# A change to a kernel

A Trainium2 kernel in raw Bass. Each change is traced through the code before it is run; then its result is given, and at the end why.

## The inputs

From the reference program:

~~~python
kernel_name = 'mk_vit_tower_d1_tok_img512_r4_0ab9c4'
~~~

The reference program's inputs, by name, type and shape:

~~~text
x: float32 [128, 3, 224, 224]
L0_tok_W: float32 [128, 2352]
L0_tok_b: float32 [128]
L0_tok_class_token: float32 [1, 128]
L0_tok_pos_embed: float32 [65, 128]
L0_attn_W_c: float32 [256, 128]
L0_ffn_ln_in_g: float32 [128]
L0_ffn_ln_in_b: float32 [128]
L0_ffn_router_w: float32 [128, 16]
L0_ffn_router_b: float32 [16]
L0_ffn_ew1: float32 [16, 128, 512]
L0_ffn_eb1: float32 [16, 512]
L0_ffn_ew2: float32 [16, 512, 128]
L0_ffn_eb2: float32 [16, 128]
L0_ffn_sw1: float32 [128, 256]
L0_ffn_sb1: float32 [256]
L0_ffn_sw2: float32 [256, 128]
L0_ffn_sb2: float32 [128]
L0_ffn_ff_ln_g: float32 [128]
L0_ffn_ff_ln_b: float32 [128]
L0_ffn_ff_w1: float32 [128, 512]
L0_ffn_ff_b1: float32 [512]
L0_ffn_ff_w2: float32 [512, 128]
L0_ffn_ff_b2: float32 [128]
~~~

## The kernel

This version passes the check below. Parts that the changes do not touch are left out, as marked.

~~~python
from contextlib import ExitStack
import numpy as np
import concourse.bass as bass
from concourse import mybir
F32 = mybir.dt.float32
F32R = mybir.dt.float32r
BF16 = mybir.dt.bfloat16
U32 = mybir.dt.uint32
I32 = mybir.dt.int32
ALU = mybir.AluOpType
ACT = mybir.ActivationFunctionType
AX = mybir.AxisListType
P = 128
D = 128
BATCH, CH, IMG, PATCH = 128, 3, 224, 28
NP = IMG // PATCH
SEQ = NP * NP
KROWS = CH * PATCH
# ... lines 19 to 21 left out
GTOK = GT * P
GIMG = GTOK // SEQ
GROUPS = PATCH_TILES // GT
TOKENS = TILES * P
E, DH, DS = 16, 512, 256
EC, SC = DH // P, DS // P
TOPK = 2
TEMP = 0.7
SHARED = 0.25
EPS = 1e-5
EROWS = 256
EH = EROWS // P
CAP = -(-TOKENS // EROWS) * EROWS + EROWS
# ... lines 35 to 44 stand in the diff
V_EB1, V_EB2 = 0, E * EC
V_SB1 = V_EB2 + E
V_SB2 = V_SB1 + SC
V_FB1 = V_SB2 + 1
V_FB2 = V_FB1 + EC
V_LG, V_LB, V_FG, V_FB, V_TB = V_FB2 + 1, V_FB2 + 2, V_FB2 + 3, V_FB2 + 4, V_FB2 + 5
V_END = V_TB + 1
def constants():
    c = np.zeros((P, C_END), np.float32)
    c[:, C_ID:C_ID + P] = np.eye(P)
    row = np.arange(P) % SEQ
    c[:, C_MASK:C_MASK + SEQ] = np.arange(SEQ)[None] < row[:, None]
# ... lines 57 to 64 left out
def build(nc, consts, x, tok_w, tok_b, cls_tok, pos, w_c, ln_g, ln_b, r_w, r_b, ew1, eb1, ew2, eb2,
          sw1, sb1, sw2, sb2, f_g, f_b, fw1, fb1, fw2, fb2, out):
    with ExitStack() as ctx:
        def sb(name, shape, dt=F32):
            return ctx.enter_context(nc.sbuf_tensor(name, shape, dt))
        def sem(name):
            return ctx.enter_context(nc.semaphore(name))
        def dram(name, shape, dt=F32):
            return nc.dram_tensor(name, shape, dt, kind="Internal").ap()
        z_rows = dram("z_rows", [ZROWS, D])
        y_rows = dram("y_rows", [EXPERT_TILES * EROWS, D])
        r_dram = dram("r_dram", [P, TILES, D])
        ht_dram = dram("ht_dram", [P, TILES, P])
        cst = sb("cst", [P, C_END])
        ident = cst[:, C_ID:C_ID + P]
        mask = cst[:, C_MASK:C_MASK + SEQ]
        iota = cst[:, C_IOTA:C_IOTA + E]
        pref = sb("pref", [P, P], BF16)
        ones = sb("ones", [P, P], BF16)
        neghalf = sb("neghalf", [P, 2 * GT])
        spare = sb("spare", [P, 1])
# ... lines 86 to 92 stand in the diff
        hcls = sb("hcls", [P, D])
        vcls = sb("vcls", [P, D])
        pos_all = sb("pos_all", [P, TILES * TOPK])
        w_all = sb("w_all", [P, TILES * TOPK])
        base = sb("base", [P, E])
        XCOLS = GIMG * NP * IMG
        XZ = XCOLS // 4
# ... lines 100 to 106 stand in the diff
            assert carved[0] <= 2 * XCOLS
            return region[:, carved[0] - n:carved[0]]
        W = EC * P
        w1b = [carve(W) for _ in range(4)]
        w2b = [carve(W).rearrange("p (c d) -> p c d", c=EC) for _ in range(4)]
        zin = [carve(EH * D).rearrange("p (h d) -> p h d", h=EH) for _ in range(4)]
        h2T = [carve(EROWS) for _ in range(2)]
        ehT = [carve(EC * EROWS).rearrange("p (c r) -> p c r", c=EC) for _ in range(2)]
        eyT = [carve(EROWS) for _ in range(2)]
        yout = [carve(EH * D).rearrange("p (h d) -> p h d", h=EH) for _ in range(2)]
        sw1_t = carve(DS)
        sw2_t = carve(SC * D).rearrange("p (c d) -> p c d", c=SC)
        fw1_t = carve(DH)
        fw2_t = carve(EC * D).rearrange("p (c d) -> p c d", c=EC)
        gat = [carve(GT * TOPK * D).rearrange("p (t k d) -> p t k d", t=GT, k=TOPK) for _ in range(2)]
        shs = carve(SC * GTOK).rearrange("p (c r) -> p c r", c=SC)
        shF = carve(GTOK)
        moe = carve(GT * D).rearrange("p (t d) -> p t d", t=GT)
        z4 = carve(GT * D).rearrange("p (t d) -> p t d", t=GT)
# ... lines 126 to 129 left out
        r_res = carve(TILES * D)
# ... lines 131 to 133 left out
        xf = sb("xf", [P, SLOTS * 2 * GTOK])
        xpair = [xf[:, u * 2 * GTOK:(u + 1) * 2 * GTOK].rearrange("p (t j) -> p t j", j=2) for u in range(SLOTS)]
# ... lines 136 to 139 left out
        def tm(name):
            return sb(name, [P, GT, D])
# ... lines 142 to 147 left out
        xs = sb("xs", [P, GIMG, SEQ])
# ... lines 149 to 197 left out
        zeros = sb("zeros", [P, EH * D])
        zsrc = zeros[:, :].rearrange("p (h d) -> p h d", h=EH)
        bank = [ctx.enter_context(nc.psum_tensor(f"bank{i}", [P, 512], F32)) for i in range(8)]
        def tiles_of(b, w=D):
            return bank[b][:, 0:GT * w].rearrange("p (t d) -> p t d", t=GT)
        pa = bank[0]
        t1, t2, s_ps, t3 = tiles_of(2), bank[3], tiles_of(1), bank[5]
        c_ps, w_ps, t4, t5 = bank[2], bank[3], tiles_of(4), bank[5]
        l_ps = bank[6][:, 0:GT * E].rearrange("p (t e) -> p t e", t=GT)
        p_ps = bank[7][:, 0:(GT + 1) * E].rearrange("p (t e) -> p t e", t=GT + 1)
        w_laid, pads_zeroed = sem("w_laid"), sem("pads_zeroed")
        ld_id, ld_const, ld_w = sem("ld_id"), sem("ld_const"), sem("ld_w")
        memset_done, dve_setup = sem("memset_done"), sem("dve_setup")
# ... lines 211 to 217 stand in the diff
        var1_ready, rstd1_ready, xh_ready, vp_ready = sem("var1_ready"), sem("rstd1_ready"), sem("xh_ready"), sem("vp_ready")
        t2_done, xT_ready, s_done, smax_ready = sem("t2_done"), sem("xT_ready"), sem("s_done"), sem("smax_ready")
        e_ready, a_ready, t3_done, aT_ready = sem("e_ready"), sem("a_ready"), sem("t3_done"), sem("aT_ready")
        c_done, cT_ready, w_done, th_ready = sem("c_done"), sem("cT_ready"), sem("w_done"), sem("th_ready")
        t4_done, var2_ready, rstd2_ready, z_ready = sem("t4_done"), sem("var2_ready"), sem("rstd2_ready"), sem("z_ready")
        r_ready, t5_done, hT_ready, l_done = sem("r_ready"), sem("t5_done"), sem("hT_ready"), sem("l_done")
        rs_ready = sem("rs_ready")
        gate_ready, gexp_ready, m2_ready, p_done, pos_ready = (
            sem("gate_ready"), sem("gexp_ready"), sem("m2_ready"), sem("p_done"), sem("pos_ready"))
        dve_step = sem("dve_step")
        r_free, hT_free = sem("r_free"), sem("hT_free")
        z_free = [sem(f"z_free{u}") for u in range(2)]
# ... lines 230 to 255 left out
        DVE_STEPS, DVE_STEPS3 = A_STEPS + R_STEPS, 3
        def bc(ap, shape):
            return ap.to_broadcast(shape)
        def groups(eng, first, last, body):
            assert (last - first) % 2 == 0
            with eng.Fori(0, (last - first) // 2) as i:
                for j in range(first, first + 2):
                    body(i * 2 + j, j % 2, i + j // 2)
        def one(body, g):
            body(g, g % 2, g // 2)
        def plain(eng):
            eng.sem_inc(wait_carried, 1)
# ... lines 268 to 274 stand in the diff
            if i >= SLOTS:
                eng.wait_ge(xpair_used, g * PAIRS + (i + 1 - SLOTS))
            elif not (isinstance(g, int) and g == 0):
                eng.wait_ge(xpair_used, (g - 1) * PAIRS + (max(range(i, PAIRS, SLOTS)) + 1))
        def zero_tails(eng, first):
            eng.wait_ge(tail_ready, 1)
            with eng.Fori(0, E // 8) as e:
                rows = [eng.value_load(tail[0:1, bass.ds(e * 4 + (first + n), 1)], min_val=0, max_val=ZROWS - EROWS)
                        for n in range(4)]
                for row in rows:
                    eng.dma_start(z_rows[bass.ds(row, EROWS)].rearrange("(h p) d -> p h d", p=P), zsrc)\
                       .then_inc(tails_zeroed, 16)
        block = ctx.enter_context(nc.Block())
        @block.sync
        def _(sp):
            def load_x(g, k):
                for b in range(GIMG):
                    dst = xb[k][0:KROWS].rearrange("p (b n w) -> p b n w", b=GIMG, n=NP)[:, b]
                    for c in range(CH):
                        src = x[bass.ds(g * GIMG + b, 1), c].rearrange("o (n y) w -> y (o n) w", y=PATCH)
                        sp.dma_start(dst[c:KROWS:CH], src).then_inc(x_loaded[k], 16)
            def reload_x(g, k):
                sp.wait_ge(xpair_used, (g - 1) * PAIRS)
                load_x(g, k)
            def stores(r, k, h, nt=GT):
                tile = r * GT - GT if nt == GT else PATCH_TILES
                sp.wait_ge(hT_ready, r + 1)
                sp.dma_start(ht_dram[:, bass.ds(tile, nt)],
                             hT[:, 0:nt * P].rearrange("p (t c) -> p t c", t=nt)).then_inc(hT_free, 16)
                sp.wait_ge(r_ready, r + 1)
# ... lines 305 to 314 stand in the diff
            def step(g, k, h):
                reload_x(g + 2, k)
                stores(g, k, h)
            reload_x(2, 0)
            stores(0, 0, 0, 1)
            groups(sp, 1, GROUPS - 3, step)
            one(step, GROUPS - 3)
            one(stores, GROUPS - 2)
            one(stores, GROUPS - 1)
            one(stores, GROUPS)
            zero_tails(sp, 0)
            def expert_weights(j, n):
# ... lines 327 to 342 left out
            sp.wait_ge(xpair_used, GROUPS * PAIRS)
            sp.wait_ge(tab_ready, 1)
            expert_weights(0, 0)
            rows = [first_row(j) for j in range(4)]
# ... lines 347 to 350 left out
            expert_rows(0, 0, rows[0])
            for j in range(1, 4):
                expert_rows(j, j, rows[j])
# ... lines 354 to 356 left out
            for dst, src in ((sw1_t, sw1), (sw2_t, sw2.rearrange("(c p) d -> p c d", p=P)), (fw1_t, fw1),
                             (fw2_t, fw2.rearrange("(c p) d -> p c d", p=P))):
                sp.dma_start(dst, src).then_inc(w3_loaded, 16)
# ... lines 360 to 366 left out
            sp.dma_start(r_res[:, PATCH_TILES * D:], r_dram[:, PATCH_TILES]).then_inc(r_loaded, 16)
# ... lines 368 to 374 left out
            def store_out(q, nt=GT):
                sp.wait_ge(out_ready, q + 2)
                res = r_res.rearrange("p (t d) -> p t d", d=D)
                for t in range(nt):
                    if nt == GT:
                        dst = out[bass.ds(q * GIMG + 2 * t, 2), 1:SEQ + 1]
                    else:
                        dst = out[:, 0]
                    sp.dma_start(dst, res[:, bass.ds(q * GT + t, 1)].rearrange("p o d -> p (o d)"))\
# ... lines 384 to 398 left out
        def _(act):
            loads = [(vecs[V_EB1:V_EB2], eb1.rearrange("e (c p) -> (e c) p", p=P)),
                     (vecs[V_EB2:V_SB1], eb2), (vecs[V_SB1:V_SB2], sb1.rearrange("(c p) -> c p", p=P)),
                     (vecs[V_SB2:V_FB1], sb2.unsqueeze(0)), (vecs[V_FB1:V_FB2], fb1.rearrange("(c p) -> c p", p=P)),
                     (vecs[V_FB2:V_LG], fb2.unsqueeze(0)), (vecs[V_LG:V_LB], ln_g.unsqueeze(0)),
                     (vecs[V_LB:V_FG], ln_b.unsqueeze(0)), (vecs[V_FG:V_FB], f_g.unsqueeze(0)),
                     (vecs[V_FB:V_TB], f_b.unsqueeze(0)), (vecs[V_TB:V_END], tok_b.unsqueeze(0)),
                     (pos_t[0:SEQ], pos[1:SEQ + 1]), (pos_t[SEQ:P], pos[1:SEQ + 1]),
                     (hcls[:, :], cls_tok[0].partition_broadcast(P)), (pos0, pos[0].partition_broadcast(P)),
                     (wc[:, :, :], w_c.rearrange("(k f) o -> f k o", k=2)), (rw[:, :], r_w),
                     (rb[:, :], r_b.partition_broadcast(P))]
            assert len(loads) == N_LOADS
# ... lines 411 to 421 stand in the diff
            act.wait_ge(setup_t, 2)
            act.activation(xclsT, bank[7][:, P:2 * P], ACT.Copy).then_inc(xclsT_ready, 1)
# ... lines 424 to 435 stand in the diff
            def take_x(g):
                act.wait_ge(t2_done, g + 1)
                act.activation(xT, t2[:, :], ACT.Copy)
                act.activation(xs[:, :, 0:SEQ - 1], t2[:, :].rearrange("p (i s) -> p i s", s=SEQ)[:, :, 0:SEQ - 1],
                               ACT.Copy).then_inc(xT_ready, 1)
            def take_z(g, k, h, nt=GT):
                if not (isinstance(g, int) and g == 0):
                    act.wait_ge(hT_free, g * 16)
                act.wait_ge(t5_done, g + 1)
                act.activation(hT[:, 0:nt * P], t5[:, 0:nt * P], ACT.Identity, scale=col(V_LG), bias=col(V_LB))\
                   .then_inc(hT_ready, 1)
            def take_r(g, k, h, nt=GT):
                if not (isinstance(g, int) and g == 0):
# ... lines 449 to 459 left out
            def take_a(g):
                act.wait_ge(t3_done, g + 1)
                act.activation(aT[:, :], t3[:, :], ACT.Copy).then_inc(aT_ready, 1)
            def take_c(g):
                act.wait_ge(c_done, g + 1)
                act.activation(cT[:, :], c_ps[:, :], ACT.Copy).then_inc(cT_ready, 1)
            def take_w(g, nt=GT):
                act.wait_ge(w_done, g + 1)
                act.activation(th[:, 0:nt * P], w_ps[:, 0:nt * P], ACT.Tanh, scale=0.5).then_inc(th_ready, 1)
            def body(g, k, h, ahead=2, nt=GT):
                def high(lo, hi):
                    if ahead:
                        copy_act(g + 1, 1 - k, h + k, lo, hi)
# ... lines 473 to 491 stand in the diff
                high_next(2, 3)
                take_w(g + 1)
                high_next(3, 4)
            take_w(0, 1)
            copy_act(0, 0, 0, 0, PAIRS)
            copy_act(1, 1, 0, 0, 1)
            take_patch(0)
            copy_act(1, 1, 0, 1, 4)
            body(0, 0, 0, nt=1)
            groups(act, 1, GROUPS - 3, body)
            one(body, GROUPS - 3)
            body(GROUPS - 2, 0, GROUPS // 2 - 1, ahead=1)
            body(GROUPS - 1, 1, GROUPS // 2 - 1, ahead=0)
# ... lines 505 to 508 left out
            def take_in(j, n):
                act.wait_ge(h2l_ready, j - 1) if n > 1 else None
                act.wait_ge(tin_done, j + 1)
                act.activation(h2T[n % 2], bank[0][:, 0:EROWS], ACT.Identity, scale=col(V_LG), bias=col(V_LB))\
                   .then_inc(h2T_ready, 1)
            def silus(j, n, ahead=True):
                ex = act.value_load(ejc[0:1, bass.ds(j, 1)], min_val=0, max_val=E - 1)
                bias = [cols[:, bass.ds(ex * EC + c, 1)] for c in range(EC)]
                for c in range(EC):
                    if c == 2 and ahead:
                        take_in(j + 1, n + 1)
                    act.wait_ge(up_done, j * EC + c + 1)
                    act.activation(ehT[n % 2][:, c], bank[1 + c][:, 0:EROWS], ACT.Silu, bias=bias[c])\
# ... lines 522 to 532 left out
            for j in range(EXPERT_TILES - 4, EXPERT_TILES):
                silus(j, j, ahead=j + 1 < EXPERT_TILES)
            def silu3(n, b, dst, bias, w):
                act.wait_ge(u_done, n + 1)
                act.activation(dst[:, 0:w], bank[b][:, 0:w], ACT.Silu, bias=bias).then_inc(u_used, 1)
# ... lines 538 to 540 left out
            def sh_out(q, nt=GT):
                act.wait_ge(shd_done, q + 1)
                act.activation(shF[:, 0:nt * P], bank[3][:, 0:nt * P], ACT.Identity, scale=SHARED, bias=sb2q[:, 0:1])\
                   .then_inc(shF_ready, 1)
            def z_in(q, nt=GT):
                act.wait_ge(tz_done, q + 1)
                act.activation(h4T[:, 0:nt * P], bank[5][:, 0:nt * P], ACT.Identity, scale=col(V_FG), bias=col(V_FB))
                act.activation(h4h[:, 0:nt * P], bank[5][:, 0:nt * P], ACT.Identity, scale=col(V_FG), bias=col(V_FB))\
# ... lines 549 to 552 left out
            def ff_out(q, nt=GT):
                act.wait_ge(ffd_done, q + 1)
                act.activation(oF[:, 0:nt * P], bank[4][:, 0:nt * P], ACT.Identity, bias=col(V_FB2)).then_inc(oF_ready, 1)
            def ht_high(q, k, h, nt=GT):
                act.wait_ge(ht_loaded[k], h * 16 + 16)
                act.activation(hth[:, 0:nt * P], ht3[k][:, 0:nt * P], ACT.Copy).then_inc(hth_ready, 1)
# ... lines 559 to 585 left out
        def _(pool):
            pool.memset(neghalf[:, :], -0.5).then_inc(memset_done, 1)
            def rstd(var_ready, n, dst, var, ready):
                pool.wait_ge(var_ready, n)
                pool.tensor_tensor(dst, var, neghalf[:, 0:var.shape[1]], ALU.pow).then_inc(ready, 1)
            pool.wait_ge(memset_done, 2)
            for u in range(2):
                at = E * CAP + u * EROWS
                pool.dma_start(z_rows[at:at + EROWS].rearrange("(h p) d -> p h d", p=P), zsrc).then_inc(z_free[u], 16)
# ... lines 595 to 618 left out
            pool.tensor_tensor(past, past, bc(dsh[:, :].unsqueeze(1), [P, TILES * TOPK, E]), ALU.mult)\
# ... lines 620 to 632 left out
            def gather(q, k, s, nt=GT):
                if s == 0:
                    pool.wait_ge(idx_ready, q + 1)
                if not (isinstance(q, int) and q < 2):
# ... lines 637 to 655 left out
            gather(2, 0, 0)
            step3(0, 0, 0)
            groups(pool, 1, GROUPS - 3, step3)
            step3(GROUPS - 3, 1, GROUPS // 2 - 2, a=1)
            step3(GROUPS - 2, 0, GROUPS // 2 - 1, b=1, a=0)
            step3(GROUPS - 1, 1, GROUPS // 2 - 1, b=0, a=0)
        @block.vector
        def _(dve):
            dve.memset(ones[:, :], 1.0)
            dve.memset(a_bd[:, :, :], 0.0)
            dve.memset(zeros[:, :], 0.0)
            dve.memset(one_e[:, :], 1.0)
# ... lines 668 to 679 stand in the diff
            def link(ins):
                n[0] += 1
                ins.then_inc(dve_setup, 1)
            def settle():
                dve.wait_ge(dve_setup, n[0])
            link(dve.tensor_copy(pref[:, :], cst[:, C_PREF:C_PREF + P]))
            link(dve.tensor_copy(base[:, :], cst[:, C_BASE:C_BASE + E]))
            link(dve.tensor_tensor(hcls[:, :], hcls[:, :], pos0, ALU.mult))
            settle()
            link(dve.bn_stats(st[:, 0], hcls[:, :]))
            settle()
            link(dve.bn_aggr(mv[:, 0], st[:, 0]))
# ... lines 692 to 701 left out
            def stats(src, nt, st, mv, link, settle):
                for t in range(nt):
                    ins = dve.bn_stats(st[:, t], src(t))
                settle(link(ins))
                plain(dve)
                for t in range(nt):
                    ins = dve.bn_aggr(mv[:, t], st[:, t])
                settle(link(ins))
            def normalise(dst, src, mv, scale, nt):
                for t in range(nt):
                    ins = dve.tensor_scalar(dst[:, t], src[:, t], mv[:, t, 0:1], scale[:, t:t + 1],
                                            ALU.subtract, ALU.mult)
                return ins
            mask3 = bc(mask.unsqueeze(1), [P, GT, SEQ])
            def attend_norm(g, k, link, settle):
# ... lines 717 to 729 stand in the diff
                slot = r * nk - nk if nt == GT else PATCH_TILES * TOPK
                def link(ins):
                    m[0] += 1
                    ins.then_inc(dve_step, 1)
# ... lines 734 to 753 stand in the diff
                src = h[1 - k][:, 0:nt] if nt == GT else hcls[:, :].unsqueeze(1)
                settle(link(dve.scalar_tensor_tensor(out=h2[:, 0:nt], in0=t4[:, 0:nt], scalar=0.5, in1=src,
                                                     op0=ALU.mult, op1=ALU.add)))
                stats(lambda t: h2[:, t], nt, st2, mv2, link, settle)
                dve.tensor_scalar(var2[:, 0:nt], mv2[:, 0:nt, 1], EPS, None, ALU.add)
                dve.tensor_scalar(var2[:, GT:GT + nt], mv2[:, 0:nt, 1], 1.0 + EPS, EPS * EPS, ALU.mult, ALU.add)\
                   .then_inc(var2_ready, 1)
                if attn:
                    dve.wait_ge(s_done, r + 1)
                    for i in range(2):
                        q = slice(i * SEQ, (i + 1) * SEQ)
                        ins = dve.tensor_tensor(s_t[q], s_ps[q, :, q], mask3[q], ALU.mult)
                    settle(link(ins))
# ... lines 767 to 773 stand in the diff
                                             in1=bc(vcls[:, :].unsqueeze(1), [P, GT, D]), op0=ALU.mult,
                                             op1=ALU.add).then_inc(vp_ready, 1)
                    dve.wait_ge(e_ready, r + 1)
                    settle(link(dve.tensor_reduce(sm[:, :], s_t[:, :, :], AX.X, ALU.add)))
                    link(dve.tensor_tensor(s_t[:, :, :], s_t[:, :, :], mask3, ALU.mult))
                    settle(link(dve.reciprocal(rsm[:, :], sm[:, :])))
                    for i in range(2):
# ... lines 781 to 794 stand in the diff
                for t in range(nt):
                    ins = dve.max(m8[:, t], lg[:, t])
                settle(link(ins))
                plain(dve)
                for t in range(nt):
                    ins = dve.max_index(i8[:, t], m8[:, t], lg[:, t])
                i8_step = link(ins)
                top = m8[:, 0:nt, 0:1]
                dve.tensor_tensor(d18[:, 0:nt, 0:E], lg[:, 0:nt], bc(top, [P, nt, E]), ALU.subtract)
                dve.tensor_tensor(d18[:, 0:nt, E:E + TOPK], m8[:, 0:nt, 0:TOPK], bc(top, [P, nt, TOPK]),
                                  ALU.subtract).then_inc(gate_ready, 1)
                settle(i8_step)
                settle(link(dve.tensor_copy(i2[:, 0:nk].rearrange("p (t k) -> p t k", k=TOPK), i8[:, 0:nt, 0:TOPK])))
                settle(link(dve.tensor_tensor(oh[:, 0:nk], bc(iota.unsqueeze(1), [P, nk, E]),
# ... lines 809 to 815 stand in the diff
                base4 = bc(base[:, :].unsqueeze(1), [P, nt, E])
                for s in range(TOPK):
                    ins = dve.tensor_tensor(pp[:, 0:nt, s], p_ps[:, 0:nt], base4, ALU.add)
                pp_step = link(ins)
                settle(gsm_step)
                gsm_step = link(dve.reciprocal(rgsm[:, 0:nt], gsm[:, 0:nt]))
                settle(pp_step)
# ... lines 823 to 829 stand in the diff
                settle(pp_step)
# ... lines 831 to 842 stand in the diff
            body(GROUPS - 2, 0, GROUPS // 2 - 1, ahead=1)
            body(GROUPS - 1, 1, GROUPS // 2 - 1, ahead=0)
            body(GROUPS, 0, GROUPS // 2, attn=False, ahead=0)
            dve.wait_ge(dve_step, GROUPS * DVE_STEPS + R_STEPS)
            dve.tensor_copy(tail[:, :], base[0:1, :]).then_inc(tail_ready, 1)
            n[0] = 0
            def tlink(ins):
                n[0] += 1
                ins.then_inc(tab_step, 1)
                dve.wait_ge(tab_step, n[0])
            ebase = cst[:, C_BASE:C_BASE + E]
            tlink(dve.tensor_tensor(cnt[:, :], base[:, :], ebase, ALU.subtract))
# ... lines 855 to 868 left out
            tlink(dve.tensor_scalar(ejc[:, :], bank[6][0:1, 0:EXPERT_TILES], float(E - 1), None, ALU.min))
            dve.tensor_copy(rowj[:, :], bank[6][0:1, P:P + EXPERT_TILES]).then_inc(tab_ready, 1)
            grid = [P, TILES * TOPK, E]
            dve.tensor_tensor(past, bc(pos_all[:, :].unsqueeze(2), grid), bc(ebase.unsqueeze(1), grid), ALU.is_ge)\
               .then_inc(past_ready, 1)
            dve.wait_ge(tab_ready, 1)
            def down_bias(j, n):
# ... lines 876 to 878 left out
                dve.tensor_scalar(eyT[n % 2], bank[5 + n % 2][:, 0:EROWS], bias, None, ALU.add).then_inc(eyT_ready, 1)
            def rows_out(j, n, h_):
                if n > 1:
                    dve.wait_ge(y_free[n % 2], h_ * 16)
                dve.wait_ge(tout_done, j + 1)
                dve.tensor_copy(yout[n % 2], bank[7][:, 0:EROWS].rearrange("p (h d) -> p h d", h=EH)).then_inc(yout_ready, 1)
# ... lines 885 to 896 left out
            def step2(j, n, q=0):
                static = isinstance(j, int)
# ... lines 899 to 915 left out
            for w, high, low in ((fw1_t, fw1h, fw1l), (sw1_t, sw1h, sw1l)):
                tlink(dve.tensor_copy(high, w))
                dve.tensor_tensor(low, w, high, ALU.subtract).then_inc(fw_parts, 1)
# ... lines 919 to 932 left out
            def mix0(q, k, h_, nt=GT):
                dve.wait_ge(gathered[0][k], h_ * (16 * GT) + 16 * nt)
                dve.wait_ge(tsh_done, q + 1)
                if not (isinstance(q, int) and q == 0):
                    dve.wait_ge(z4_ready, q)
                add_rows(q, k, 0, nt, mix0_done)
            def step_of(q, at):
                dve.wait_ge(dve_step3, q * DVE_STEPS3 + at)
            def mix1(q, k, h_, nt=GT):
                dve.wait_ge(gathered[1][k], h_ * (16 * GT) + 16 * nt)
# ... lines 943 to 949 left out
            def norm(q, nt=GT):
# ... lines 951 to 957 left out
                res = r_res[:, bass.ds(q * GTOK, nt * D)].rearrange("p (t d) -> p t d", t=nt)
# ... lines 959 to 962 left out
            def z_out(q, nt=GT):
                dve.wait_ge(rstd4_ready, q + 1)
                if not (isinstance(q, int) and q == 0):
# ... lines 966 to 968 left out
            def out3(q, nt=GT):
                dve.wait_ge(tout3_done, q + 1)
                res = r_res[:, bass.ds(q * GTOK, nt * D)].rearrange("p (t d) -> p t d", t=nt)
# ... lines 972 to 975 left out
            def step3(q, k, h_, out=GT, m1=GT, m2=GT, m3=GT, sh3=GT):
# ... lines 977 to 986 left out
                if m2:
                    mix0(q + 2, k, h_ + 1, m2)
                    mix1(q + 2, k, h_ + 1, m2)
# ... lines 990 to 1007 left out
            mix0(1, 1, 0)
            mix1(1, 1, 0)
            mix_stats(1)
            step3(0, 0, 0, out=0)
            groups(dve, 1, GROUPS - 3, step3)
            step3(GROUPS - 3, 1, GROUPS // 2 - 2, m3=1, sh3=1)
            step3(GROUPS - 2, 0, GROUPS // 2 - 1, m2=1, m3=0, sh3=0)
            step3(GROUPS - 1, 1, GROUPS // 2 - 1, m1=1, m2=0, m3=0, sh3=0)
            step3(GROUPS, 0, GROUPS // 2, m1=0, m2=0, m3=0, sh3=0)
            out3(GROUPS, 1)
        @block.tensor
# ... lines 1019 to 1040 stand in the diff
                    ins = pe.transpose(dst(t), src(t), ident)
                ins.then_inc(done, 1)
            def scores(g):
                pe.wait_ge(xT_ready, g + 1)
                for t in range(GT):
                    ins = pe.matmul(s_ps[:, t], xT[:, t * P:(t + 1) * P],
                                    xs[:, 2 * t:2 * t + 2].rearrange("p i s -> p (i s)"), start=True, stop=True)
                ins.then_inc(s_done, 1)
            def context(g):
                pe.wait_ge(vp_ready, g + 1)
                pe.wait_ge(aT_ready, g + 1)
                for t in range(GT):
# ... lines 1053 to 1077 left out
            def body(g, k, h, ahead=True, nt=GT):
                def patches(lo, hi):
                    if ahead:
                        patch(g + 1, lo, hi)
                pe.wait_ge(hF_ready, g + 1)
                transposes(lambda t: t1[:, t], lambda t: hF[:, t * P:(t + 1) * P], GT, t1_done)
                patches(0, 1)
                t_th(g, nt)
                patches(1, 3)
                pe.wait_ge(xh_ready, g + 1)
                transposes(lambda t: t2[:, t * P:(t + 1) * P], lambda t: xh[:, t], GT, t2_done)
                patches(3, 4)
                scores(g)
                patches(4, 7)
                pe.wait_ge(a_ready, g + 1)
                transposes(lambda t: t3[:, t * P:(t + 1) * P], lambda t: a_bd[:, t], GT, t3_done)
                patches(7, 8)
                context(g)
# ... lines 1096 to 1104 stand in the diff
            pe.wait_ge(ld_const, 16 * N_LOADS)
            pe.transpose(bank[7][:, 0:V_END], vecs, ident[0:V_END, 0:V_END]).then_inc(setup_t, 1)
            pe.wait_ge(cols_ready, 1)
# ... lines 1108 to 1114 stand in the diff
            patch(0, 0, PAIRS)
            body(0, 0, 0, nt=1)
            groups(pe, 1, GROUPS - 1, body)
            body(GROUPS - 1, 1, GROUPS // 2 - 1, ahead=False)
            t_th(GROUPS)
            t_zz(GROUPS, 0)
            gates(GROUPS, 0)
            ranks(GROUPS)
            pe.wait_ge(ejt_ready, 1)
            for c in range(2):
                ins = pe.transpose(bank[6][0:1, c * P:(c + 1) * P], ejt[:, c:c + 1], ident)
            ins.then_inc(tej_done, 1)
            def t_in(j, n, h):
# ... lines 1128 to 1130 left out
                for i in range(EH):
                    ins = pe.transpose(bank[0][:, i * P:(i + 1) * P], zin[n % 4][:, i], ident)
                ins.then_inc(tin_done, 1)
            def t_out(j, n):
# ... lines 1135 to 1137 left out
                for i in range(EH):
                    ins = pe.transpose(bank[7][:, i * P:(i + 1) * P], eyT[n % 2][:, i * P:(i + 1) * P], ident)
                ins.then_inc(tout_done, 1)
            def up(j, n, h):
# ... lines 1142 to 1144 left out
                for c in range(EC):
                    if n > 0:
                        pe.wait_ge(eh_ready, j * EC + (c + 1 - EC))
                    for i, (w, v) in enumerate(terms):
                        ins = pe.matmul(bank[1 + c][:, 0:EROWS], w[n % 2][:, c * P:(c + 1) * P], v[n % 2],
                                        start=i == 0, stop=i == len(terms) - 1)
                    ins.then_inc(up_done, 1)
            def down(j, n, h):
                pe.wait_ge(w2_loaded[n % 4], h * 16 + 16)
                for c in range(EC):
                    pe.wait_ge(eh_ready, j * EC + c + 1)
                    ins = pe.matmul(bank[5 + n % 2][:, 0:EROWS], w2b[n % 4][:, c], ehT[n % 2][:, c],
                                    start=c == 0, stop=c == EC - 1)
                ins.then_inc(down_done, 1)
            def step2(j, n, h, first=0):
                if not (isinstance(j, int) and j + 1 >= EXPERT_TILES):
                    t_in(j + 1, n + 1, h + (n % 4 + 1) // 4)
                if not (isinstance(j, int) and j >= EXPERT_TILES):
                    up(j, n, h)
                if n - 2 >= first:
                    t_out(j - 2, n - 2)
                if n - 1 >= first and not (isinstance(j, int) and j > EXPERT_TILES):
# ... lines 1167 to 1175 left out
            def in_parts(dst, c, terms, nt):
                for i, (w, v) in enumerate(terms):
                    ins = pe.matmul(dst, w[:, c * P:(c + 1) * P], v[:, 0:nt * P], start=i == 0, stop=i == len(terms) - 1)
                ins.then_inc(u_done, 1)
            def sh_up(q, n, nt=GT):
                pe.wait_ge(htl_ready, q + 1)
                for c in range(SC):
                    if not (isinstance(n, int) and n + c < 3):
                        pe.wait_ge(u_used, n + c - 2)
                    in_parts(bank[(4 + c) % 3][:, 0:nt * P], c, ((sw1h, hth), (sw1h, htl), (sw1l, hth)), nt)
            def sh_down(q, n, nt=GT):
                pe.wait_ge(u_used, n)
                for c in range(SC):
                    ins = pe.matmul(bank[3][:, 0:nt * P], sw2_t[:, c], shs[:, c, 0:nt * P], start=c == 0, stop=c == SC - 1)
                ins.then_inc(shd_done, 1)
            def t_sh(q, nt=GT):
                pe.wait_ge(shF_ready, q + 1)
                transposes(lambda t: bank[6][:, t * P:(t + 1) * P], lambda t: shF[:, t * P:(t + 1) * P], nt, tsh_done)
            def t_z(q, nt=GT):
                pe.wait_ge(z4_ready, q + 1)
                transposes(lambda t: bank[5][:, t * P:(t + 1) * P], lambda t: z4[:, t], nt, tz_done)
            def ff_up(q, n, nt=GT):
                pe.wait_ge(h4l_ready, q + 1)
                for c in range(EC):
                    if c > 1:
                        pe.wait_ge(u_used, n + (c - 3))
                    in_parts(bank[FF_BANK[c]][:, 0:nt * P], c, ((fw1h, h4h), (fw1h, h4l), (fw1l, h4h)), nt)
            def ff_down(q, n, nt, sh2, z1):
                for c in range(EC):
                    pe.wait_ge(u_used, n + c + 1)
                    ins = pe.matmul(bank[4][:, 0:nt * P], fw2_t[:, c], ffs[:, c, 0:nt * P], start=c == 0, stop=c == EC - 1)
# ... lines 1207 to 1212 left out
            def t_out3(q, nt=GT):
                pe.wait_ge(oF_ready, q + 1)
                pe.wait_ge(out_ready, q + 1)
                transposes(lambda t: bank[7][:, t * P:(t + 1) * P], lambda t: oF[:, t * P:(t + 1) * P], nt, tout3_done)
# ... lines 1217 to 1248 left out
def kernel(**inputs):
# ... lines 1250 to 1257 left out
    for name, a in arrays.items():
        args.append(nc.dram_tensor(name, a.shape, _mybir.dt.from_np(a.dtype), kind="ExternalInput").ap())
    out = nc.dram_tensor("out_0", (BATCH, SEQ + 1, D), _mybir.dt.float32, kind="ExternalOutput").ap()
# ... lines 1261 to 1263 left out
~~~

## The check

Each version is built for the chip and then run in the instruction-level simulator with its race detector on. The run must end, and the outputs must be finite and agree with the reference within bounds. A version can fail by a data race, a semaphore race, a deadlock, NaN or inf, wrong values, a read of memory that it has not written, or a refusal by the build. The simulator fills memory that was never written with NaN and refuses most reads of bytes that still belong to an earlier tile.

## Change 1, to the kernel above

~~~diff
--- before.py
+++ after.py
@@ -35,10 +35,14 @@
 EXPERT_TILES = (TOKENS * TOPK + E * (EROWS - 1)) // EROWS
 SPARE_TILES = EXPERT_TILES - TOKENS * TOPK // EROWS
 ZROWS = E * CAP + SPARE_TILES * EROWS
-PAIRS = PATCH // 2
+MAIN = 21
+BLOCKS = ((0, 32), (32, 64), (64, KROWS))
+EXTRA = PATCH - MAIN
+W_TILES = -(-MAIN // 4)
+FOURTH = 96
+assert MAIN == len(BLOCKS) * EXTRA
+PAIRS = -(-MAIN // 2)
 SLOTS = 5
-BY_DVE = (2,5,8,11,)
-BY_ACT = tuple(i for i in range(PAIRS) if i not in BY_DVE)
 N_LOADS = 18
 C_ID, C_MASK, C_CLS, C_KEEP, C_IOTA, C_PREF, C_BASE, C_TILE = 0, 128, 192, 193, 194, 210, 338, 354
 C_END = C_TILE + 1
@@ -86,7 +90,7 @@
         cols = sb("cols", [P, V_END])
         sb2q = sb("sb2q", [P, 1])
         pos_t = sb("pos_t", [P, D])
-        wp = sb("wp", [P, PATCH, D])
+        wp = sb("wp", [P, MAIN, D])
         wc = sb("wc", [P, 2, D])
         rw = sb("rw", [P, E])
         rb = sb("rb", [P, E])
@@ -100,7 +104,8 @@
         region = sb("region", [P, 2 * XCOLS])
         xb = [region[:, u * XCOLS:(u + 1) * XCOLS] for u in range(2)]
         wnat = region[:, XCOLS:XCOLS + CH * PATCH * PATCH].rearrange("h (c y x) -> h c y x", c=CH, y=PATCH)
-        wlaid = region[:, XCOLS + CH * PATCH * PATCH:XCOLS + 2 * CH * PATCH * PATCH].rearrange("h (y c x) -> h y c x", c=CH, x=PATCH)
+        wlaid = region[:, XCOLS + CH * PATCH * PATCH:XCOLS + CH * PATCH * PATCH + P * MAIN]\
+            .rearrange("h (r s) -> h r s", s=MAIN)
         carved = [0]
         def carve(n):
             carved[0] += n
@@ -211,7 +216,8 @@
         cls_var, cls_rstd, xcls_ready = sem("cls_var"), sem("cls_rstd"), sem("xcls_ready")
         setup_t, wp_t = sem("setup_t"), sem("wp_t")
         cols_ready, xclsT_ready = sem("cols_ready"), sem("xclsT_ready")
-        xact_ready, xdve_ready, xpair_used = sem("xact_ready"), sem("xdve_ready"), sem("xpair_used")
+        xact_ready, block_moved, xpair_used = sem("xact_ready"), sem("block_moved"), sem("xpair_used")
+        gap_zeroed = [sem(f"gap_zeroed{u}") for u in range(2)]
         wp_ready = sem("wp_ready")
         x_loaded = [sem(f"x_loaded{u}") for u in range(2)]
         hF_ready, t1_done, h_ready = sem("hF_ready"), sem("t1_done"), sem("h_ready")
@@ -268,7 +274,11 @@
         def col(n):
             return cols[:, n:n + 1]
         def pixels(k, i):
-            return xb[k][0:KROWS].rearrange("p (t x) -> p t x", x=PATCH)[:, :, 2 * i:2 * i + 2]
+            return xb[k].rearrange("p (t x) -> p t x", x=PATCH)[:, :, 2 * i:min(2 * i + 2, MAIN)]
+        def block_parts(k, n):
+            lo, hi = BLOCKS[n]
+            buf = xb[k].rearrange("p (t x) -> p t x", x=PATCH)
+            return buf[FOURTH:FOURTH + hi - lo, :, n * EXTRA:(n + 1) * EXTRA], buf[lo:hi, :, MAIN:PATCH]
         def pair_of(i):
             return xpair[i % SLOTS]
         def wait_slot(eng, g, i):
@@ -305,10 +315,17 @@
                 sp.dma_start(r_dram[:, bass.ds(tile, nt)], rr[:, 0:nt]).then_inc(r_free, 16)
             sp.dma_start(cst[:, :], consts).then_inc(ld_id, 16)
             sp.dma_start(wnat, tok_w.rearrange("h (c y x) -> h c y x", c=CH, y=PATCH)).then_inc(ld_w, 16)
+            def zero_gaps(k):
+                for lo, hi in ((KROWS, FOURTH), (FOURTH + BLOCKS[-1][1] - BLOCKS[-1][0], P)):
+                    n = zeros.shape[1]
+                    dst = xb[k][lo:hi].rearrange("p (r c) -> p r c", c=n)
+                    sp.dma_start(dst, zeros[lo:hi, :].unsqueeze(1).to_broadcast([hi - lo, XCOLS // n, n])).then_inc(gap_zeroed[k], 16)
             load_x(0, 0)
-            sp.wait_ge(wp_t, PATCH // 4)
+            sp.wait_ge(memset_done, 2)
+            zero_gaps(0)
+            sp.wait_ge(wp_t, W_TILES)
+            zero_gaps(1)
             load_x(1, 1)
-            sp.wait_ge(memset_done, 2)
             for s in range(2, SPARE_TILES):
                 at = E * CAP + s * EROWS
                 sp.dma_start(z_rows[at:at + EROWS].rearrange("(h p) d -> p h d", p=P), zsrc).then_inc(spare_zeroed, 16)
@@ -411,11 +428,13 @@
             for dst, src in loads:
                 act.dma_start(dst, src).then_inc(ld_const, 16)
             act.wait_ge(ld_w, 16)
-            act.activation(wlaid[:, :, CH - 1], wnat[:, CH - 1], ACT.Copy).then_inc(w_laid, 1)
-            act.wait_ge(pads_zeroed, 2)
-            for b in range(PATCH // 4):
+            act.wait_ge(pads_zeroed, 1)
+            for c in range(1, CH):
+                act.activation(wlaid[:, c:KROWS:CH], wnat[:, c, :, 0:MAIN], ACT.Copy).then_inc(w_laid, 1)
+            for b in range(W_TILES):
+                n = min(4, MAIN - 4 * b)
                 act.wait_ge(wp_t, b + 1)
-                act.activation(wp[0:KROWS, 4 * b:4 * b + 4].rearrange("p x h -> p (x h)"), bank[b][0:KROWS, :], ACT.Copy)\
+                act.activation(wp[:, 4 * b:4 * b + n].rearrange("p x h -> p (x h)"), bank[b][:, 0:n * P], ACT.Copy)\
                    .then_inc(wp_ready, 1)
             act.wait_ge(setup_t, 1)
             act.activation(cols[:, :], bank[7][:, 0:V_END], ACT.Copy).then_inc(cols_ready, 1)
@@ -424,12 +443,12 @@
             act.activation(xs[:, :, SEQ - 1], bank[7][:, P:P + GIMG], ACT.Copy)
             act.wait_ge(cols_ready, 1)
             def copy_act(g, k, h, lo, hi):
-                if lo == 0:
-                    act.wait_ge(x_loaded[k], h * (16 * GIMG * CH) + 16 * GIMG * CH)
                 for i in range(lo, hi):
-                    if i in BY_ACT:
-                        wait_slot(act, g, i)
-                        act.activation(pair_of(i)[0:KROWS], pixels(k, i), ACT.Copy).then_inc(xact_ready, 1)
+                    for n in range(len(BLOCKS)):
+                        if 2 * i <= n * EXTRA < 2 * i + 2:
+                            act.wait_ge(block_moved, g * len(BLOCKS) + (n + 1))
+                    wait_slot(act, g, i)
+                    act.activation(pair_of(i)[:, :, 0:min(2, MAIN - 2 * i)], pixels(k, i), ACT.Copy).then_inc(xact_ready, 1)
             def take_patch(g):
                 act.wait_ge(xpair_used, g * PAIRS + PAIRS)
                 act.activation(hF[:, :], pa[:, :], ACT.Identity, bias=col(V_TB)).then_inc(hF_ready, 1)
@@ -473,19 +492,17 @@
                 def high_next(lo, hi):
                     if ahead > 1:
                         copy_act(g + 2, k, h + 1, lo, hi)
-                high(4, 7)
+                high(4, 6)
                 take_x(g)
-                high(7, 9)
+                high(6, 8)
                 take_s(g)
-                high(9, 10)
+                high(8, 10)
                 take_a(g)
-                high(10, 11)
+                high(10, PAIRS)
                 take_c(g)
                 take_z(g, k, h, nt)
-                high(11, 12)
                 take_r(g, k, h, nt)
                 route_b(g, nt)
-                high(12, 14)
                 high_next(0, 2)
                 if ahead:
                     take_patch(g + 1)
@@ -668,12 +685,18 @@
             for buf in (var1, var2):
                 dve.memset(buf[:, :], 1.0)
             dve.memset(rstd2[:, :], 1.0).then_inc(memset_done, 1)
-            for buf in (wp[64:P], xf[64:P]):
-                dve.memset(buf, 0.0).then_inc(pads_zeroed, 1)
-            dve.wait_ge(pads_zeroed, 2)
+            dve.memset(wlaid, 0.0).then_inc(pads_zeroed, 1)
+            dve.wait_ge(pads_zeroed, 1)
             dve.wait_ge(ld_w, 16)
-            for c in range(CH - 1):
-                dve.tensor_copy(wlaid[:, :, c], wnat[:, c]).then_inc(w_laid, 1)
+            dve.tensor_copy(wlaid[:, 0:KROWS:CH], wnat[:, 0, :, 0:MAIN]).then_inc(w_laid, 1)
+            for j, (lo, hi) in enumerate(BLOCKS):
+                for c in range(CH):
+                    first = lo + (c - lo) % CH
+                    rows = len(range(first, hi, CH))
+                    y = (first - c) // CH
+                    at = FOURTH + first - lo
+                    dve.tensor_copy(wlaid[:, at:at + CH * (rows - 1) + 1:CH, j * EXTRA:(j + 1) * EXTRA],
+                                    wnat[:, c, y:y + rows, MAIN:PATCH]).then_inc(w_laid, 1)
             dve.wait_ge(ld_id, 16)
             dve.wait_ge(ld_const, 16 * N_LOADS)
             n = [0]
@@ -717,13 +740,13 @@
                 dve.wait_ge(h_ready, g + 1)
                 stats(lambda t: h[k][:, t], GT, st, mv, link, settle)
                 dve.tensor_scalar(var1[:, :], mv[:, :, 1], EPS, None, ALU.add).then_inc(var1_ready, 1)
-            def copy_dve(g, k, h, lo, hi):
-                for i in range(lo, hi):
-                    if i in BY_DVE:
-                        if i == BY_DVE[0]:
-                            dve.wait_ge(x_loaded[k], h * (16 * GIMG * CH) + 16 * GIMG * CH)
-                        wait_slot(dve, g, i)
-                        dve.tensor_copy(pair_of(i)[0:KROWS], pixels(k, i)).then_inc(xdve_ready, 1)
+            def move_block(g, k, h, n):
+                if n == 0:
+                    if isinstance(g, int) and g < 2:
+                        dve.wait_ge(gap_zeroed[g], 32)
+                    dve.wait_ge(x_loaded[k], h * (16 * GIMG * CH) + 16 * GIMG * CH)
+                dst, src = block_parts(k, n)
+                dve.tensor_copy(dst, src).then_inc(block_moved, 1)
             def body(r, k, h_, nt=GT, attn=True, ahead=2):
                 m = [0]
                 nk = nt * TOPK
@@ -734,20 +757,21 @@
                     return m[0]
                 def settle(n):
                     dve.wait_ge(dve_step, r * DVE_STEPS + n)
-                def low(lo, hi):
+                def move(n):
                     if ahead:
-                        copy_dve(r + 1, 1 - k, h_ + k, lo, hi)
+                        move_block(r + 1, 1 - k, h_ + k, n)
+                def move_next(n):
+                    if ahead > 1:
+                        move_block(r + 2, k, h_ + 1, n)
                 if attn:
                     dve.wait_ge(t1_done, r + 1)
                     dve.tensor_tensor(h[k][:, :, :], t1, bc(pos_t[:, :].unsqueeze(1), [P, GT, D]), ALU.mult)\
                        .then_inc(h_ready, 1)
                     attend_norm(r, k, link, settle)
-                low(3, 4)
-                low(4, 5)
                 if attn:
                     dve.wait_ge(rstd1_ready, r + 1)
                     normalise(xh, h[k], mv, rstd1, GT).then_inc(xh_ready, 1)
-                low(5, 6)
+                move(2)
                 dve.wait_ge(t4_done, r + 1)
                 if not (isinstance(r, int) and r == 0):
                     dve.wait_ge(r_ready, r)
@@ -767,7 +791,6 @@
                     settle(link(dve.tensor_reduce(mx[:, :], s_t[:, :, :], AX.X, ALU.max)))
                     dve.tensor_tensor(s_t[:, :, :], s_t[:, :, :], bc(mx[:, :].unsqueeze(2), [P, GT, SEQ]),
                                       ALU.subtract).then_inc(smax_ready, 1)
-                low(6, 7)
                 if attn:
                     dve.wait_ge(xh_ready, r + 1)
                     dve.scalar_tensor_tensor(out=vp[:, :, :], in0=xh[:, :, :], scalar=cst[:, C_KEEP:C_KEEP + 1],
@@ -781,14 +804,12 @@
                         q = slice(i * SEQ, (i + 1) * SEQ)
                         ins = dve.tensor_tensor(a_bd[q, :, q], s_t[q], bc(rsm[q, :].unsqueeze(2), [SEQ, GT, SEQ]), ALU.mult)
                     ins.then_inc(a_ready, 1)
-                low(7, 8)
                 dve.wait_ge(rstd2_ready, r + 1)
                 dve.wait_ge(z_free[k], h_ * (16 * TOPK * GT) + 16 - (0 if k == 1 or nt == 1 else 16 * TOPK * (GT - 1)))
                 normalise(z[k], h2, mv2, rstd2[:, GT:2 * GT], nt).then_inc(z_ready, 1)
                 link(dve.tensor_scalar(rs1[:, 0:nt], rstd2[:, 0:nt], 1.0, None, ALU.add))
                 settle(link(dve.tensor_tensor(rs2[:, 0:nt], mv2[:, 0:nt, 0], rstd2[:, 0:nt], ALU.mult)))
                 dve.tensor_scalar(rs2[:, 0:nt], rs2[:, 0:nt], -1.0, 0.5, ALU.mult, ALU.add).then_inc(rs_ready, 1)
-                low(8, 10)
                 dve.wait_ge(l_done, r + 1)
                 settle(link(dve.tensor_tensor(lg[:, 0:nt], l_ps[:, 0:nt], bc(rb[:, :].unsqueeze(1), [P, nt, E]), ALU.add)))
                 plain(dve)
@@ -809,7 +830,6 @@
                                               bc(i2[:, 0:nk].unsqueeze(2), [P, nk, E]), ALU.is_equal)))
                 oh4 = oh[:, 0:nk].rearrange("p (t k) e -> p t k e", k=TOPK)
                 dve.tensor_tensor(m2[:, 0:nt], oh4[:, :, 0], oh4[:, :, 1], ALU.add).then_inc(m2_ready, 1)
-                low(10, 12)
                 dve.wait_ge(gexp_ready, r + 1)
                 gsm_step = link(dve.tensor_reduce(gsm[:, 0:nt], d18[:, 0:nt, 0:E], AX.X, ALU.add))
                 dve.wait_ge(p_done, r + 1)
@@ -823,7 +843,7 @@
                 link(dve.tensor_tensor(base[:, :], base[:, :], p_ps[:, nt], ALU.add))
                 pk = pp[:, 0:nt].rearrange("p t k e -> p (t k) e")
                 pp_step = link(dve.tensor_tensor(pk, pk, oh[:, 0:nk], ALU.mult))
-                low(12, 13)
+                move_next(0)
                 settle(gsm_step)
                 w_out = w_all[:, bass.ds(slot, nk)].rearrange("p (t k) -> p t k", k=TOPK)
                 dve.tensor_tensor(w_out, d18[:, 0:nt, E:E + TOPK], bc(rgsm[:, 0:nt].unsqueeze(2), [P, nt, TOPK]), ALU.mult)
@@ -831,12 +851,12 @@
                 settle(link(dve.tensor_reduce(posf[:, 0:nk], pk, AX.X, ALU.add)))
                 dve.tensor_copy(pos_all[:, bass.ds(slot, nk)], posf[:, 0:nk])
                 dve.tensor_copy(posg[k][:, 0:nk], posf[:, 0:nk]).then_inc(pos_ready, 1)
-                low(13, 14)
-                if ahead > 1:
-                    copy_dve(r + 2, k, h_ + 1, 0, 3)
+                move_next(1)
                 assert m[0] == A_STEPS * attn + R_STEPS, m[0]
-            copy_dve(0, 0, 0, 0, PAIRS)
-            copy_dve(1, 1, 0, 0, 3)
+            for j in range(len(BLOCKS)):
+                move_block(0, 0, 0, j)
+            for j in range(2):
+                move_block(1, 1, 0, j)
             body(0, 0, 0, nt=1)
             groups(dve, 1, GROUPS - 3, body)
             one(body, GROUPS - 3)
@@ -1019,22 +1039,17 @@
         def _(pe):
             pe.wait_ge(ld_id, 16)
             pe.wait_ge(memset_done, 2)
-            pe.wait_ge(w_laid, CH)
-            for px in range(PATCH):
-                ins = pe.transpose(bank[px // 4][0:KROWS, (px % 4) * P:(px % 4 + 1) * P],
-                                   wlaid[:, :, :, px].rearrange("h y c -> h (y c)"), ident)
-                if px % 4 == 3:
+            pe.wait_ge(w_laid, CH + CH * len(BLOCKS))
+            for s in range(MAIN):
+                ins = pe.transpose(bank[s // 4][:, (s % 4) * P:(s % 4 + 1) * P], wlaid[:, :, s], ident)
+                if s % 4 == 3 or s == MAIN - 1:
                     ins.then_inc(wp_t, 1)
             WARM = 3
             def patch(g, lo, hi):
                 for i in range(lo, hi):
-                    if i in BY_ACT:
-                        pe.wait_ge(xact_ready, g * len(BY_ACT) + (BY_ACT.index(i) + 1))
-                    else:
-                        pe.wait_ge(xdve_ready, g * len(BY_DVE) + (BY_DVE.index(i) + 1))
-                    for j in range(2):
-                        px = 2 * i + j
-                        ins = pe.matmul(pa[:, :], wp[:, px], pair_of(i)[:, :, j], start=px == 0, stop=px == PATCH - 1)
+                    pe.wait_ge(xact_ready, g * PAIRS + (i + 1))
+                    for s in range(2 * i, min(2 * i + 2, MAIN)):
+                        ins = pe.matmul(pa[:, :], wp[:, s], pair_of(i)[:, :, s % 2], start=s == 0, stop=s == MAIN - 1)
                     ins.then_inc(xpair_used, 1)
             def transposes(dst, src, nt, done):
                 for t in range(nt):
@@ -1096,9 +1111,8 @@
                 t_zz(g, k, nt)
                 patches(8, 9)
                 gates(g, k, nt)
-                patches(9, 11)
+                patches(9, PAIRS)
                 ranks(g, nt)
-                patches(11, PAIRS)
                 pe.matmul(w_ps[:, :], wc[:, 1], xT[:, :], start=True, stop=False)
                 pe.wait_ge(cT_ready, g + 1)
                 pe.matmul(w_ps[:, :], wc[:, 0], cT[:, :], start=False, stop=True).then_inc(w_done, 1)
@@ -1108,7 +1122,7 @@
             pe.wait_ge(xcls_ready, 1)
             pe.transpose(bank[7][:, P:2 * P], xcls, ident).then_inc(setup_t, 1)
             pe.wait_ge(xclsT_ready, 1)
-            pe.wait_ge(wp_ready, PATCH // 4)
+            pe.wait_ge(wp_ready, W_TILES)
             pe.matmul(w_ps[:, 0:P], wc[:, 1], xclsT, start=True, stop=True).then_inc(w_done, 1)
             for _ in range(WARM):
                 pe.matmul(bank[1][:, :], a_bd[:, 0], a_bd[:, :].rearrange("p t d -> p (t d)"), start=True, stop=True)
~~~

### Trace

1. The diff, hunk by hunk.
- Constants: `MAIN=21`, `BLOCKS`, `EXTRA=7`, `W_TILES=6`, `FOURTH=96`, `PAIRS` 14→11. `BY_DVE` and `BY_ACT` go.
- `wp` shrinks to 21 columns; `wlaid` becomes [128, 128, 21].
- Semaphores: `xdve_ready` becomes `block_moved`; `gap_zeroed[2]` is new.
- `pixels` spans all partitions; `block_parts` is new.
- SP: `zero_gaps` is added, and the `memset_done` wait moves up.
- ACT: weight layout, `wp` evacuation, `copy_act`, new `high` ranges.
- DVE: `wlaid` memset and copies, `move_block` for `copy_dve`, all `low` calls removed.
- PE: 21 transposes, a new `patch`, new `patches` tail, `W_TILES`.

2. Layout arithmetic. Image row y, channel c sits on partition 3y+c, 0..83. Pixel columns 21..27 of partitions 0-31, 32-63, 64-83 go to partitions 96.. at columns 0-6, 7-13, 14-20. Weights: for block j the loop takes `first = lo + (c - lo) % CH`, so for lo=32: c=0 gives first=33, y=11; c=1 gives 34, y=11; c=2 gives 32, y=10. The row `at = FOURTH + first - lo` is 97, 98, 96, step 3, columns j·7.. from `wnat[..., MAIN:PATCH]`. This matches `move_block`, whose row lo+d goes to 96+d. For block 2, 20 rows are split as 7, 7, 6, ending at 115. Every product is present once.

3. Is every byte of `wlaid` written before the transposes? `dve.memset(wlaid, 0.0)` covers it; ACT waits `pads_zeroed >= 1`, DVE waits on itself and on `ld_w`. The `w_laid` increments are ACT 2, DVE 1, DVE 9: 12, and PE waits `CH + CH * len(BLOCKS)` = 12, so all must land. Rows written by the two engines are disjoint (residue 0 and rows 96+ against residues 1 and 2). Size: 2352 + 2688 = 5040 columns past XCOLS. Taking GT=4 (a 512-column `hF` and one bank), GIMG is 8 and XCOLS 14336, so it fits.

4. Transposes: s=0..20 into `bank[s // 4]`, banks 0..5; `wp_t` rises at s=3, 7, 11, 15, 19, 20, six times = `W_TILES`. ACT copies bank b after `wp_t >= b + 1`, with n=1 for b=5, so it reads only the 128 written columns. PE is then writing another bank. PE reuses `w_ps` (bank 3), bank 1 and `pa` only after `wp_ready >= 6`. No bank conflict arises.

5. `zero_gaps`: partitions 84..95 and 116..127, 12 each; n=256, 14336/256=56, so the source broadcast [12, 56, 256] matches the destination. `zeros` is memset on DVE before the `rstd2` memset that raises `memset_done`; the Trainium skill describes the VectorE queue as strict FIFO, and SP waits for 2. `zero_gaps(1)` overwrites `wnat`/`wlaid`; the wait `wp_t >= W_TILES` puts it after the last transpose, and the `wnat` readers finished before `w_laid` reached 12. `load_x` touches rows 0..83 only, so the two DMA sets are disjoint.

6. Could DVE write rows 116..127 before the zero DMA lands? For group 0 and 1, `move_block` with n=0 waits `gap_zeroed[g] >= 32`, two DMAs of 16 each: only the full count passes. Both calls use literal g, so the `isinstance` test holds. Later reloads never touch rows 84+, so the zeros persist; columns 14..20 of rows 116..127 are never rewritten.

7. `move_block` operands: one SBUF input starting at partition 0, 32 or 64, output at 96, with 32 or 20 partitions. With one tensor input, it cannot be the two-input instruction of the quadrant hazard, and no DVE instruction in this kernel has two SBUF inputs starting in different quadrants. Source columns 21..27 and destination columns 0..20 lie on disjoint partitions for blocks 0 and 1 and for block 2 (64..83).

8. ACT ordering. i=0 waits `g*3+1`, i=3 (columns 6, 7) waits `g*3+2`, i=7 (14, 15) waits `g*3+3`. ACT dropped its own `x_loaded` wait; `move_block` n=0 waits for it before incrementing `block_moved`, so it holds transitively. DVE is the only incrementer, in order: group 0 blocks 0..2, group 1 blocks 0, 1, then body r gives block 2 of r+1 and blocks 0, 1 of r+2. Counts after body 0: 3+2+1+2=8, matching group 2's second block. At the end, `ahead=1` gives only the last block and `ahead=0` nothing.

9. Buffer reuse: `reload_x(g)` waits `xpair_used >= (g-1)*11`, so group g-2 has been multiplied, hence copied by ACT, hence moved by DVE. The next `move_block` into rows 96+ waits for that reload. This closes write-after-read for both.

10. Slots: i=10 copies one column (20); PE reads `s % 2` = 0 for s=20. i<5 waits on previous pairs 10, 6, 7, 8, 9; each is the last user of its slot. The removed `xf` memset leaves no unread pad, since ACT now writes all 128 partitions.

11. Is there a wait cycle in a middle body g? ACT `high(4, 6)` i=5 needs pair 0 of g+1 used: `patches(0, 1)`. `take_x` needs `xh_ready`, before DVE `move(2)`; then i=7 needs block 2, which follows `xh` with no further wait. `patches(4, 7)` needs pairs up to 6, copied by `high(6, 8)` before `take_s`. Pairs 8, 9 need 3, 4 used; pair 10 needs 5 used, before `t3`. `high_next(0, 2)` needs `move_next(0)`, after `gexp_ready` and `p_done`: ACT has issued `route_b`, and PE reaches `ranks` after `patches(9, PAIRS)`, whose pairs ACT already copied. Its `x_loaded` needs SP's `reload_x(g + 2)`, waiting only on group g. `move_next(1)` comes with no ACT wait between. No cycle appears.

12. PE ranges 0-1, 1-3, 3-4, 4-7, 7-8, 8-9, 9-11 cover 11 pairs, start at s=0, stop at s=20. Removed `low` calls carried only slot waits; neighbouring DVE operations keep their own `settle` lines.

13. Weighing: the printed lines show no fault. The riskiest access is ACT reading partitions 84..127 of `xb`, closed by `dve.wait_ge(gap_zeroed[g], 32)` and `block_moved`. Remaining risk lies in left-out lines and in fp32 summation order near routing ties. The forecast is a pass.

Verdict before the run: it passes the check (chance of passing: 84 in 100).

### Result

The version passed the check. It also gave the right result on a Trainium2 chip.

## Why change 1 passed

A near version read memory that it had not written, or went out of bounds:

~~~text
RuntimeError: Attempt to read data for sbuf tensor region (id: 23) accessed memory that's partially uninitialized
~~~

From that version to this one:

~~~diff
--- before.py
+++ after.py
@@ -275,5 +275,5 @@
             return cols[:, n:n + 1]
         def pixels(k, i):
-            return xb[k].rearrange("p (t x) -> p t x", x=PATCH)[:, :, 2 * i:2 * i + 2]
+            return xb[k].rearrange("p (t x) -> p t x", x=PATCH)[:, :, 2 * i:min(2 * i + 2, MAIN)]
         def block_parts(k, n):
             lo, hi = BLOCKS[n]
@@ -449,5 +449,5 @@
                             act.wait_ge(block_moved, g * len(BLOCKS) + (n + 1))
                     wait_slot(act, g, i)
-                    act.activation(pair_of(i), pixels(k, i), ACT.Copy).then_inc(xact_ready, 1)
+                    act.activation(pair_of(i)[:, :, 0:min(2, MAIN - 2 * i)], pixels(k, i), ACT.Copy).then_inc(xact_ready, 1)
             def take_patch(g):
                 act.wait_ge(xpair_used, g * PAIRS + PAIRS)
~~~

The likeliest break was the odd tail. `MAIN` is 21, so pair 10 of 11 holds only column 20.

In `xb[0]`, column 21 has no writer on partitions 96 to 115:
- `load_x` fills rows 0 to 83.
- `zero_gaps` fills 84 to 95 and 116 to 127.
- `move_block` fills rows 96 up, but only columns 0 to 20.

The near version's `pixels` took `2 * i:2 * i + 2`, columns 20 and 21 on all 128 partitions. The two differing lines clip the source to `min(2 * i + 2, MAIN)` and the destination to `min(2, MAIN - 2 * i)`. The message says "partially uninitialized" of the sbuf tensor `region`, of which `xb` is a view, without naming the instruction. The two versions differ only in ACT's copy of pair 10, so that copy is the faulting read, first met in group 0 from `xb[0]`: the rest of that read is written.

PE takes `s` only up to 20 from pair 10, so the stray column would have reached no matmul. The rule, that every byte this read covers must have been written, is the checker's and comes from the message.

The rest of the pass rests on `dve.wait_ge(gap_zeroed[g], 32)`, on `block_moved`, which delays ACT until each moved column block is in place, and on `reload_x`'s wait for the group that used the buffer.

The trace in hindsight. Step 10 decided it: "i=10 copies one column (20)", matched by PE's `s % 2` = 0. It did not say that column 21 is unwritten on rows 96 to 115, and step 13, which named ACT's read of partitions 84..127 as the riskiest access, credited only `gap_zeroed` and `block_moved`, neither of which covers that column; the clipping does. Step 3's size and step 5's 56 repeats rest on an assumed GT=4, since the lines defining it are left out. The pass, with the right result on the chip, settles the doubts of step 13 about left-out lines and summation order for these inputs.

To carry over. When a paired loop is cut to an odd count and its reads are widened to all partitions, list the writers of the last pair's second column on each partition range, and check that both source and destination are clipped there.
